# A change to a kernel

A Trainium2 kernel in raw Bass. Each change is traced through the code before it is run; then its result is given, and at the end why.

## The inputs

The reference program's inputs, by name, type and shape:

~~~text
x: float32 [2, 64, 1024]
ctx_4096: float32 [2, 1024, 1024]
L0_xattn_x1_scale: float32 [1]
L0_xattn_x1_zp: float32 [1]
L0_xattn_x2_scale: float32 [1]
L0_xattn_x2_zp: float32 [1]
L0_attn_Wq: float32 [1024, 1024]
L0_attn_Wk: float32 [256, 1024]
L0_attn_Wv: float32 [256, 1024]
L0_attn_Wo: float32 [1024, 1024]
L0_ffn_qweight: int8 [1024, 1024]
L0_ffn_scales: float32 [1024]
L0_ffn_bias: float32 [1024]
L0_ffn_lora_A: float32 [16, 1024]
L0_ffn_lora_B: float32 [1024, 16]
~~~

## The kernel

This version passes the check below. Parts that the changes do not touch are left out, as marked.

~~~python
import struct
from contextlib import ExitStack
import concourse.bass as bass
from concourse import mybir
P = 128
B, T, E = 2, 64, 1024
KT = E // P
HALF = 512
HKV, DH = 8, 32
A, R = 2, 4
G = 4
LORA_R = 16
LORA_SCALE = 2.0
EPS = 1e-5
GROUPS, TG = 4, 32
KEYS = [TG, 2 * TG]
HIGH_BYTE = 0x64
BF16_ONE = 0x3F80
HALF_BASE = 1024.0
HALF_FILL = struct.unpack("<f", bytes([0, HIGH_BYTE, 0, HIGH_BYTE]))[0]
WIDEN = [(0, slice(0, 4)), (0, slice(4, 8)), (1, slice(0, 4)), (1, slice(4, 8))]
FILLS = [(0, 4), (4, 4), (8, 4), (12, 4)]
UNITS = B * KT
# ... lines 24 to 30 left out
ALU = mybir.AluOpType
ACT = mybir.ActivationFunctionType
AX = mybir.AxisListType
PIECES = [(0, 2), (2, 2), (4, 4)]
LAST_PIECES = [slice(0, HALF), slice(HALF, E)]
QUARTER = HALF // 2
OUT_PIECES = [(0, HALF // 2), (HALF // 2, HALF), (HALF + HALF // 2, HALF // 2)]
A_COLS = 2 * LORA_R
WO_PIECES = [(0, 2 * P), (2 * P, 4 * P), (6 * P, 2 * P)]
WO_PAD = 16
def unit(b, k):
    return k * B + b
C_ID, C_COS, C_SIN = 0, P, P + DH
C_ALL = P + 2 * DH
X_PAR, X_ID, X_MASK = E, E + 4, E + 4 + P // 2
X_ALL = X_MASK + T // 2
S1, S2, Z1, Z2 = range(4)
def build(nc, x, ctx_in, ctx_last, consts, wk_in, wv_in, wq_in, wo_in, qwT, aT, bT, bias, scales, out):
    with ExitStack() as es:
        def sb(name, shape, dt):
            return es.enter_context(nc.sbuf_tensor(name, shape, dt))
        def sem(name):
            return es.enter_context(nc.semaphore(name))
        def at(name, address, shape, dt):
            return nc.alloc_sbuf_tensor_at(name, shape, dt, offset=address)
        banks = es.enter_context(nc.psum_tensor("bank", [P, 8 * HALF], F32))
        bank = [banks[:, i * HALF:(i + 1) * HALF] for i in range(8)]
        raw = sb("raw", [P, UNITS * E], F32)
        raw_at = nc.sbuf_base - 4 * UNITS * E
        turned = sb("turned", [P, 4 * E], F32)
        turned_at = nc.sbuf_base - 16 * E
        ctxq = sb("ctxq", [P, UNITS * E], F16)
        ctx_bytes = ctxq[:, :].bitcast(U8).rearrange("p (n two) -> p n two", two=2)
        wq = sb("wq", [P, 2, KT, HALF], F32)
        wq_at = nc.sbuf_base - 4 * KT * E
        wk = sb("wk", [P, KT, R * A * DH], F32)
        wv = sb("wv", [P, KT, R * A * DH], F32)
        cst = sb("cst", [P, C_ALL], F32)
        sc = sb("sc", [P, 9], F32)
        z_u8 = sb("z_u8", [P, 1], U8)
        x_row = sb("x_row", [P, X_ALL], F32)
        xs, par = x_row[:, 0:E], x_row[:, X_PAR:X_ID]
        identb, mask = x_row[:, X_ID:X_MASK].bitcast(BF16), x_row[:, X_MASK:X_ALL].bitcast(BF16)
        x0r = sb("x0r", [P, E], F32)
        x1 = sb("x1", [P, E], F32)
        x1c = sb("x1c", [P, E], F32)
        nrm = sb("nrm", [P, E], F32)
        nT = sb("nT", [P, KT, P], F32)
        y_u8 = sb("y_u8", [P, E], U8)
        warmb = sb("warmb", [P, HALF], BF16)
        q1 = sb("q1", [P, E], BF16)
        q1T = sb("q1T", [P, KT, P], BF16)
# ... lines 83 to 88 left out
        sqsum = sb("sqsum", [P, 3], F32)
        rs = sb("rs", [P, 3, 5], F32)
        rot_tab = sb("rot_tab", [P, 2 * DH], F32)
        rowsum = sb("rowsum", [P, 2], F32)
        warm = sb("warm", [P, 1], F32)
        kr = sb("kr", [P, A * R * DH], F32)
        v2 = sb("v2", [P, A * R * DH], F32)
        kT = sb("kT", [P, 2, A * R * TG], F32)
# ... lines 97 to 117 left out
        att = ctxq[:, :].bitcast(F32)
        sS, eS = (att[:, c0:c0 + 2048].rearrange("p (a r h b k) -> p a r h b k", a=A, r=R, h=2, b=B)
                  for c0 in (0, 2048))
        pT = att[:, 4096:6144].rearrange("p (a r h q) -> p a r h q", a=A, r=R, h=2)
        qr = att[:, 6144:7168]
        rot = att[:, 7168:8192]
        qT = turned[:, 0:E].rearrange("p (a r q) -> p a r q", a=A, r=R)
        x1T = turned[:, 2 * E:3 * E].rearrange("p (k t) -> p k t", k=KT)
        cT = turned[:, E:2 * E].rearrange("p (k t) -> p k t", k=KT)
        base = turned[:, 2 * E:3 * E]
        outs = att[:, 0:E]
        sq_out = rot
        ident = cst[:, C_ID:C_ID + P]
        cos, sin = rot_tab[:, 0:DH], rot_tab[:, DH:2 * DH]
        XT = [None, [bank[0], bank[1]], [bank[2], bank[3], bank[4]]]
        MTP = bank[6]
        XP = [bank[0], bank[1]]
        QP, KP, VP = [bank[6], bank[7]], bank[7], bank[1]
        SCO = [bank[2], bank[3], bank[4], bank[5]]
        score_banks = banks[:, 2 * HALF:6 * HALF].rearrange("p (b h n) -> p b h n", b=B, h=2)
        PTP = [[bank[0], bank[6]], [bank[2], bank[4]]]
        CTP = [[bank[1], bank[0]], [bank[3], bank[5]]]
        WOP = [bank[0], bank[6], bank[7]]
        FFP = [bank[5], bank[7], bank[1]]
        LDP = bank[0]
        LUP = [bank[6], bank[2]]
        s_cst, s_x = sem("ident_ready"), sem("x_params_ident_and_mask_loaded")
        s_tabs = sem("rotary_loaded")
        s_ctx = [sem(f"ctx{c}_loaded") for c in range(KT - 1 + len(LAST_PIECES))]
        s_wq = [sem(f"wq{c}_loaded") for c in range(4)]
        s_wk, s_wv = [sem(f"wk{c}_loaded") for c in range(2)], sem("wv_loaded")
        s_wo = [sem(f"wo{c}_loaded") for c in range(4)]
        s_qw, s_scl, s_bia = sem("qw_loaded"), sem("scales_loaded"), sem("bias_loaded")
        s_aT, s_bT = sem("aT_loaded"), sem("bT_loaded")
        s_out = sem("out_stored")
        s_warm = sem("warm_ready")
        s_wb = sem("keep_warm_operand_ready")
# ... lines 155 to 160 left out
        s_nw = sem("newton_step")
# ... lines 162 to 173 left out
        s_mean = sem("mean_ready")
        s_psum = sem("first_sums_added")
        s_nt = sem("turned")
        s_x1T = sem("x1_turned_in_sbuf")
        s_nT = sem("nT_ready")
        s_sq = sem("squares_summed")
        s_tab = sem("rotation_tables_ready")
        s_q = sem("q_done")
        s_k = sem("k_done")
        s_v = sem("v_done")
        s_v2 = sem("v2_ready")
        s_rp = sem("rotation_products")
        s_rk = sem("rotated")
        s_qT = sem("qT_ready")
        s_kTo, s_kTp = sem("keys_of_own_group_turned"), sem("keys_of_group_ahead_copied")
        s_z = sem("masked_exponentials_zeroed")
        s_pe = sem("even_probabilities_ready")
        s_s = sem("scores_done")
        s_max = sem("rowmax_ready")
        s_sub = sem("scores_shifted")
        s_exp = sem("exp_ready")
        s_pt = sem("exp_transposed")
        s_pT = sem("pT_ready")
        s_c = sem("attention_done")
        s_sum = sem("rowsum_ready")
# ... lines 199 to 213 left out
        def halves():
            return [(h, slice(h * HALF, (h + 1) * HALF)) for h in range(2)]
        def ctx_words(b, k, cols):
            if k < KT - 1:
                return raw[:, unit(b, k) * E + cols.start:unit(b, k) * E + cols.stop]
            half0 = cols.start - cols.start % HALF
            at0 = unit(0, k) * E + B * half0 + b * HALF + cols.start - half0
            width = cols.stop - cols.start
            return raw[:, at0:at0 + width]
        def scores_of(h, a):
            n = KEYS[h]
            return score_banks[:, :, h, a * R * n:(a + 1) * R * n].rearrange("p b (r k) -> p b r k", r=R)
        def of_parity(tile, h, a):
            return tile[:, a, :, h, :, 0:KEYS[h]].rearrange("p r b k -> p b r k")
        def attention(a, b):
            return (cT[:, 4 * a:4 * a + 4, b * T:(b + 1) * T].rearrange("p i (h t) -> p i h t", h=2),
                    CTP[a][b][:, 0:2 * P].rearrange("p (h i t) -> p i h t", h=2, i=G))
        def ffn_out(j):
            at0 = A_COLS if j == 0 else 0
            return FFP[j][:, at0:at0 + OUT_PIECES[j][1]]
        def wide(piece):
            h, ks = piece
            cols = slice(h * HALF, (h + 1) * HALF)
            return qwf[:, ks, cols], qw8[:, ks, cols]
        def fill(engine, c):
            u0, n = FILLS[c]
            words = ctxq[:, u0 * E:(u0 + n) * E].bitcast(F32)
            engine.memset(words, HALF_FILL).then_inc(s_fill[c], 1)
        @block.sync
        def _(sp):
            sp.dma_start(x_row[:, :], x).then_inc(s_x, 16)
            raw_v = raw[:, :].rearrange("p (k b n) -> p k b n", k=KT, b=B)
            last_words = raw[:, B * (KT - 1) * E:]
            for k in range(KT - 1):
                sp.dma_start(raw_v[:, k], ctx_in[k]).then_inc(s_ctx[k], 16)
            for j, cols in enumerate(LAST_PIECES):
                c0, c1 = B * cols.start, B * cols.stop
                sp.dma_start(last_words[:, c0:c1], ctx_last[:, c0:c1]).then_inc(s_ctx[KT - 1 + j], 16)
            for c in range(2):
                ks = slice(4 * c, 4 * c + 4)
                sp.dma_start(wk[:, ks, :], wk_in[:, ks, :]).then_inc(s_wk[c], 16)
            sp.dma_start(cst[:, P:C_ALL], consts).then_inc(s_tabs, 16)
            for c in range(4):
                h, kk = divmod(c, 2)
                ks = slice(4 * kk, 4 * kk + 4)
                sp.dma_start(wq[:, h, ks, :], wq_in[c]).then_inc(s_wq[c], 16)
                if c == 0:
                    sp.dma_start(aTs[:, :, :], aT.rearrange("p (k n) -> p k n", k=KT)).then_inc(s_aT, 16)
                    sp.dma_start(bTs[:, :], bT).then_inc(s_bT, 16)
                if c == 2:
                    sp.dma_start(wv[:, :, :], wv_in).then_inc(s_wv, 16)
            sp.wait_ge(s_u8, B * (KT - 1) + len(LAST_PIECES))
            sp.wait_ge(s_u8a, 1 + 2 * len(LAST_PIECES))
            for c in range(4):
                sp.dma_start(wo[:, 2 * c:2 * c + 2, :], wo_in[c]).then_inc(s_wo[c], 16)
            sp.dma_start(qw_words, qwT.rearrange("(k p) n -> p k n", p=P)).then_inc(s_qw, 16)
            sp.dma_start(bia, bias.partition_broadcast(P)).then_inc(s_bia, 16)
            sp.dma_start(scl, scales.partition_broadcast(P)).then_inc(s_scl, 16)
            for j, (at0, n) in enumerate(OUT_PIECES):
                sp.wait_ge(s_fin, j + 1)
                sp.dma_start(out[:, at0:at0 + n], outs[:, at0:at0 + n]).then_inc(s_out, 16)
            sp.wait_ge(s_out, 16 * len(OUT_PIECES))
        @block.scalar
        def _(act):
            def deviation(i):
                act.wait_ge(s_var, i + 1)
                nc.scalar.activation(rs[:, i, 1:2], rs[:, i, 0:1], ACT.Sqrt).then_inc(s_sd, 1)
            def squares(i):
                if i == 1:
                    act.wait_ge(s_mean, 1)
                    nc.scalar.activation(sq_out, x1[:, :], ACT.Square, bias=mean1,
                                         accum_out=sqsum[:, i:i + 1]).then_inc(s_sq, 1)
                else:
                    act.wait_ge(s_x2, len(WO_PIECES))
                    nc.scalar.activation(sq_out, nrm[:, :], ACT.Square,
                                         accum_out=sqsum[:, i:i + 1]).then_inc(s_sq, 1)
            act.wait_ge(s_warm, 1)
            nc.scalar.activation(warm[:, :], warm[:, :], ACT.Sqrt).then_inc(s_warm, 1)
            act.wait_ge(s_x, 16)
            deviation(0)
            act.wait_ge(s_y, 1)
            nc.scalar.activation(q1[:, :], y_u8[:, :], ACT.Identity, bias=sc[:, 3:4],
                                 accum_out=rowsum[:, 0:1]).then_inc(s_q1, 1)
            act.wait_ge(s_q1t, 1)
            nc.scalar.activation(q1T[:, :, :], XT[1][0][:, :].bitcast(BF16), ACT.Copy).then_inc(s_q1T, 1)
            nc.scalar.activation(ident, identb, ACT.Copy).then_inc(s_cst, 1)
            act.wait_ge(s_fill[3], 1)
            def quantise_second(k, cols):
                u = unit(1, k)
                nc.scalar.activation(ctx_bytes[:, u * E:(u + 1) * E, 0][:, cols], ctx_words(1, k, cols),
                                     ACT.Identity, scale=sc[:, 1:2], bias=par[:, Z2:Z2 + 1]).then_inc(s_u8a, 1)
            act.wait_ge(s_ctx[KT - 2], 16)
            quantise_second(KT - 2, LAST_PIECES[0])
            for j, cols in enumerate(LAST_PIECES):
                act.wait_ge(s_ctx[KT - 1 + j], 16)
                for c0 in (cols.start, cols.start + QUARTER):
                    quantise_second(KT - 1, slice(c0, c0 + QUARTER))
            for j, done in enumerate((1, 3)):
                act.wait_ge(s_nt, done)
                nc.scalar.activation(x1T[:, 4 * j:4 * j + 4, :], XT[1][j][:, :], ACT.Copy).then_inc(s_x1T, 1)
            squares(1)
            deviation(1)
            nc.scalar.activation(warm[:, :], warm[:, :], ACT.Exp).then_inc(s_warm, 1)
            act.wait_ge(s_kTo, 1)
            for g in (1, 3):
                nc.scalar.activation(kT[g * TG:(g + 1) * TG, 0, :], kT[(g - 1) * TG:g * TG, 1, :],
                                     ACT.Copy).then_inc(s_kTp, 1)
            def exponent(a, h):
                act.wait_ge(s_sub, 2 * a + 2 - h)
                nc.scalar.activation(of_parity(eS, h, a), of_parity(sS, h, a), ACT.Exp,
                                     scale=float(DH) ** -0.5).then_inc(s_exp, 1)
            def take_pT(a, h):
                act.wait_ge(s_pt, 2 * a + 2 - h)
                nc.scalar.activation(pT[:, a, :, h, :], PTP[a][h][:, :].rearrange("p (r q) -> p r q", r=R),
                                     ACT.Copy).then_inc(s_pT, 1)
            def take_attention(a, b):
                act.wait_ge(s_c, a + 1)
                nc.scalar.activation(*attention(a, b), ACT.Copy).then_inc(s_cT, 1)
            def take_values():
                act.wait_ge(s_v, 1)
                act.wait_ge(s_nw, 8)
                nc.scalar.activation(v2[:, :], VP[:, 0:2 * P], ACT.Copy, scale=rs[:, 1, 4:5]).then_inc(s_v2, 1)
            def sum_wo(n, k):
                act.wait_ge(s_wo[k // 2], 16)
                if n >= 2:
                    act.wait_ge(s_ws, n - 1)
                nc.scalar.activation(unused[n % 2], wo[:, k, :], ACT.Copy,
                                     accum_out=wo_sum[:, k:k + 1]).then_inc(s_ws, 1)
            exponent(0, 1)
            exponent(0, 0)
            sum_wo(0, 0)
            take_pT(0, 1)
            sum_wo(1, 1)
            sum_wo(2, 2)
            take_values()
            take_pT(0, 0)
            take_attention(0, 0)
            take_attention(0, 1)
            sum_wo(3, 4)
            exponent(1, 1)
            exponent(1, 0)
            sum_wo(4, 5)
            take_pT(1, 1)
            take_pT(1, 0)
            take_attention(1, 0)
            nc.scalar.activation(warm[:, :], warm[:, :], ACT.Sqrt).then_inc(s_warm, 1)
            act.wait_ge(s_qw, 16)
            nc.scalar.activation(*wide(WIDEN[3]), ACT.Copy).then_inc(s_qwf, 1)
            for j, (at0, n) in enumerate(WO_PIECES):
                act.wait_ge(s_nt, len(PIECES) + j + 1)
                nc.scalar.activation(n_hi[:, at0 // P:(at0 + n) // P, :], XT[2][j][:, 0:n], ACT.Copy).then_inc(s_hi, 1)
            squares(2)
            act.wait_ge(s_ff, 1)
            nc.scalar.activation(dn4.rearrange("p (c n) -> p c n", c=4),
                                 FFP[0][:, 0:A_COLS].unsqueeze(1).to_broadcast([P, 4, A_COLS]),
                                 ACT.Copy).then_inc(s_dn, 1)
            deviation(2)
            act.wait_ge(s_ldT, 1)
            nc.scalar.activation(lora[:, :], LDP[:, 0:P], ACT.Copy, scale=LORA_SCALE).then_inc(s_lh, 1)
        @block.gpsimd
        def _(pool):
# ... lines 375 to 380 left out
            for a in range(A):
                nc.gpsimd.memset(eS[:, a, :, 0, :, TG:2 * TG], 0.0).then_inc(s_z, 1)
            pool.wait_ge(s_bT, 16)
            nc.gpsimd.tensor_copy(bF[:, :], bTs[:, :]).then_inc(s_bh, 1)
            pool.wait_ge(s_bh, 1)
            for q in (1, 3):
                rows = slice(q * P // 4, (q + 1) * P // 4)
                nc.gpsimd.tensor_tensor(bF[rows, :], bTs[rows, :], bF[rows, :], ALU.subtract).then_inc(s_bF, 1)
            pool.wait_ge(s_bF, 2)
            def divide_even(a):
                e4 = of_parity(eS, 0, a)
                pool.wait_ge(s_inv, 2 * a + 2)
                nc.gpsimd.tensor_tensor(e4, e4, rinv[:, a, 0].unsqueeze(3).to_broadcast([P, B, R, TG]),
                                        ALU.mult).then_inc(s_pe, 1)
# ... lines 395 to 406 left out
        def _(dve):
            nc.vector.memset(warm[:, :], 1.0).then_inc(s_warm, 1)
            fill(nc.vector, 0)
            def newton(i):
                dve.wait_ge(s_sd, i + 1)
                nc.vector.reciprocal(rs[:, i, 2:3], rs[:, i, 1:2]).then_inc(s_nw, 1)
                dve.wait_ge(s_nw, 4 * i + 1)
                nc.vector.scalar_tensor_tensor(out=rs[:, i, 3:4], in0=rs[:, i, 2:3], scalar=rs[:, i, 0:1],
                                               in1=rs[:, i, 2:3], op0=ALU.mult, op1=ALU.mult).then_inc(s_nw, 1)
                dve.wait_ge(s_nw, 4 * i + 2)
                nc.vector.tensor_scalar(rs[:, i, 3:4], rs[:, i, 3:4], -0.5, 1.5, ALU.mult, ALU.add).then_inc(s_nw, 1)
                dve.wait_ge(s_nw, 4 * i + 3)
                nc.vector.tensor_tensor(rs[:, i, 4:5], rs[:, i, 3:4], rs[:, i, 2:3], ALU.mult).then_inc(s_nw, 1)
                dve.wait_ge(s_nw, 4 * i + 4)
            def turn_and_centre():
                dve.wait_ge(s_x1, len(LAST_PIECES))
                nc.vector.tensor_scalar(mean1, psum[:, 1, 0:1], psum[:, 1, 1:2], -1.0 / E,
                                        ALU.add, ALU.mult).then_inc(s_mean, 1)
                dve.wait_ge(s_nt, 2)
                for j, (k, n) in enumerate(PIECES):
                    dve.wait_ge(s_x1T, 1 if j < 2 else 2)
                    nc.vector.scalar_tensor_tensor(out=nT[:, k:k + n, :], in0=MTP[:, 0:P].unsqueeze(1).to_broadcast([P, n, P]),
                                                   scalar=-1.0 / E, in1=x1T[:, k:k + n, :], op0=ALU.mult,
                                                   op1=ALU.add).then_inc(s_nT, 1)
            def x2_centred(j):
                at0, n = WO_PIECES[j]
                cols = slice(at0, at0 + n)
                skip = 1 if j == 0 else 0
                dve.wait_ge(s_o, j + 1)
                nc.vector.tensor_tensor(nrm[:, cols], WOP[j][:, skip:skip + n], x1c[:, cols], ALU.add).then_inc(s_x2, 1)
            def split_low(j):
                k, n = WO_PIECES[j][0] // P, WO_PIECES[j][1] // P
                dve.wait_ge(s_hi, j + 1)
                nc.vector.tensor_tensor(n_lo[:, k:k + n, :], XT[2][j][:, 0:n * P].rearrange("p (k t) -> p k t", k=n),
                                        n_hi[:, k:k + n, :], ALU.subtract).then_inc(s_lo, 1)
            def variance(i):
                dve.wait_ge(s_sq, i)
                nc.vector.tensor_scalar(rs[:, i, 0:1], sqsum[:, i:i + 1], 1.0 / E, EPS,
                                        ALU.mult, ALU.add).then_inc(s_var, 1)
# ... lines 446 to 450 left out
            dve.wait_ge(s_mv, 1)
            nc.vector.tensor_scalar(rs[:, 0, 0:1], mv[:, 1:2], EPS, None, ALU.add).then_inc(s_var, 1)
            nc.vector.reciprocal(sc[:, 0:2], par[:, S1:S2 + 1])
            nc.vector.tensor_copy(z_u8[:, :], par[:, Z1:Z1 + 1])
            nc.vector.tensor_tensor(sc[:, 2:3], par[:, S1:S1 + 1], par[:, S2:S2 + 1], ALU.mult)
            nc.vector.tensor_scalar(sc[:, 4:5], par[:, Z2:Z2 + 1], HALF_BASE, None, ALU.add).then_inc(s_sc, 1)
            dve.wait_ge(s_sc, 1)
            nc.vector.tensor_scalar(sc[:, 3:4], z_u8[:, :], -1.0, None, ALU.mult)
# ... lines 459 to 471 left out
            def quantise(b, k, cols):
                u = unit(b, k)
                to = ctx_bytes[:, u * E:(u + 1) * E, 0]
                nc.vector.tensor_scalar(to[:, cols], ctx_words(b, k, cols), sc[:, 1:2], par[:, Z2:Z2 + 1],
                                        ALU.mult, ALU.add).then_inc(s_u8, 1)
# ... lines 477 to 480 left out
            for k in range(KT - 1):
# ... lines 482 to 486 left out
                if k % 2 == 0:
                    dve.wait_ge(s_fill[k // 2], 1)
                for b in range(B if k < KT - 2 else 1):
                    quantise(b, k, slice(0, E))
            quantise(1, KT - 2, LAST_PIECES[1])
            for j, cols in enumerate(LAST_PIECES):
                dve.wait_ge(s_ctx[KT - 1 + j], 16)
                quantise(0, KT - 1, cols)
            dve.wait_ge(s_x0r, 1)
            for j, cols in enumerate(LAST_PIECES):
                dve.wait_ge(s_xp, j + 1)
                nc.vector.scalar_tensor_tensor(out=x1[:, cols], in0=XP[j][:, 0:cols.stop - cols.start], scalar=sc[:, 2:3],
                                               in1=x0r[:, cols], op0=ALU.mult, op1=ALU.add,
                                               accum_out=psum[:, 1, j:j + 1]).then_inc(s_x1, 1)
            turn_and_centre()
            variance(1)
            newton(1)
            dve.wait_ge(s_tabs, 16)
            nc.vector.tensor_scalar(rot_tab[:, :], cst[:, C_COS:C_COS + 2 * DH], rs[:, 1, 4:5], None,
                                    ALU.mult).then_inc(s_tab, 1)
            def rotate(n, src, dst, tmp, heads):
                s4 = src.rearrange("p (h d) -> p h d", d=DH)
                d3 = dst.rearrange("p (h d) -> p h d", d=DH)
                t3 = tmp.rearrange("p (h d) -> p h d", d=DH)
                hd = DH // 2
                nc.vector.tensor_tensor(d3, s4, cos.unsqueeze(1).to_broadcast([P, heads, DH]), ALU.mult)
                nc.vector.tensor_tensor(t3[:, :, 0:hd], s4[:, :, hd:DH],
                                        sin[:, 0:hd].unsqueeze(1).to_broadcast([P, heads, hd]), ALU.mult)
                nc.vector.tensor_tensor(t3[:, :, hd:DH], s4[:, :, 0:hd],
                                        sin[:, hd:DH].unsqueeze(1).to_broadcast([P, heads, hd]),
                                        ALU.mult).then_inc(s_rp, 1)
                dve.wait_ge(s_rp, n + 1)
                nc.vector.tensor_tensor(dst, dst, tmp, ALU.add).then_inc(s_rk, 1)
# ... lines 520 to 522 left out
            dve.wait_ge(s_rk, 1)
            nc.vector.transpose(kT[:, 1, :], kr[:, :]).then_inc(s_kTo, 1)
            def turn_queries(a):
                dve.wait_ge(s_rk, a + 2)
                nc.vector.transpose(qT[:, a].rearrange("p r q -> p (r q)"),
                                    qr[:, a * HALF:(a + 1) * HALF]).then_inc(s_qT, 1)
            dve.wait_ge(s_q, 1)
            rotate(1, QP[0][:, :], qr[:, 0:HALF], rot[:, 0:HALF], 16)
            turn_queries(0)
            def row_sum(k):
                dve.wait_ge(s_wo[k // 2], 16)
                nc.vector.tensor_reduce(wo_sum[:, k:k + 1], wo[:, k, :], AX.X, ALU.add).then_inc(s_wsv, 1)
            def shift(a, h):
                n = 2 * a + 2 - h
                dve.wait_ge(s_s, a + 1)
                s4, top = scores_of(h, a), rmax[:, a, h]
                nc.vector.tensor_reduce(top, s4, AX.X, ALU.max).then_inc(s_max, 1)
                dve.wait_ge(s_max, n)
                nc.vector.tensor_tensor(of_parity(sS, h, a), s4, top.unsqueeze(3).to_broadcast([P, B, R, KEYS[h]]),
                                        ALU.subtract).then_inc(s_sub, 1)
            def probabilities(a, h):
                n = 2 * a + 2 - h
                e4 = of_parity(eS, h, a)
                dve.wait_ge(s_exp, n)
                nc.vector.tensor_reduce(rsum[:, a, h], e4, AX.X, ALU.add).then_inc(s_sum, 1)
                dve.wait_ge(s_sum, n)
                nc.vector.reciprocal(rinv[:, a, h], rsum[:, a, h]).then_inc(s_inv, 1)
                if h == 1:
                    dve.wait_ge(s_inv, n)
                    nc.vector.tensor_tensor(e4, e4, rinv[:, a, h].unsqueeze(3).to_broadcast([P, B, R, KEYS[h]]),
                                            ALU.mult).then_inc(s_p, 1)
            shift(0, 1)
            shift(0, 0)
            probabilities(0, 1)
            probabilities(0, 0)
            dve.wait_ge(s_q, 2)
            rotate(2, QP[1][:, :], qr[:, HALF:E], rot[:, HALF:E], 16)
            turn_queries(1)
            row_sum(3)
            shift(1, 1)
            shift(1, 0)
            probabilities(1, 1)
            probabilities(1, 0)
            row_sum(6)
            row_sum(7)
            dve.wait_ge(s_c, 2)
            nc.vector.tensor_copy(*attention(1, 1)).then_inc(s_cTd, 1)
            dve.wait_ge(s_o, 1)
            nc.vector.tensor_scalar(mean[:, 2:3], WOP[0][:, 0:1], -1.0 / E, mean1,
                                    ALU.mult, ALU.add).then_inc(s_mean, 1)
            dve.wait_ge(s_mean, 2)
            nc.vector.tensor_scalar(x1c[:, :], x1[:, :], mean[:, 2:3], None, ALU.add).then_inc(s_x1c, 1)
            dve.wait_ge(s_x1c, 1)
            x2_centred(0)
            x2_centred(1)
            def residual(x2_pieces, c0, c1):
                dve.wait_ge(s_x2, x2_pieces)
                nc.vector.scalar_tensor_tensor(out=base[:, c0:c1], in0=nrm[:, c0:c1], scalar=mean[:, 2:3],
                                               in1=bia[:, c0:c1], op0=ALU.subtract, op1=ALU.add).then_inc(s_x2b, 1)
            split_low(0)
            dve.wait_ge(s_bia, 16)
# ... lines 584 to 594 left out
            def scaled(j):
                at0, n = OUT_PIECES[j]
                cols = slice(at0, at0 + n)
                dve.wait_ge(s_ff, j + 1)
                nc.vector.scalar_tensor_tensor(out=outs[:, cols], in0=ffn_out(j), scalar=rs[:, 2, 4:5],
                                               in1=scl[:, cols], op0=ALU.mult, op1=ALU.mult).then_inc(s_t, 1)
            def final(j):
                at0, n = OUT_PIECES[j]
                cols = slice(at0, at0 + n)
                dve.wait_ge(s_t, j + 1)
                dve.wait_ge(s_xl, 1 if at0 + n <= HALF else 2)
                nc.vector.tensor_tensor(outs[:, cols], outs[:, cols], base[:, cols], ALU.add).then_inc(s_fin, 1)
            def add_lora(h):
                cols = slice(h * HALF, (h + 1) * HALF)
                dve.wait_ge(s_x2b, h + 1)
                dve.wait_ge(s_lu, h + 1)
                nc.vector.scalar_tensor_tensor(out=base[:, cols], in0=LUP[h][:, :], scalar=rs[:, 2, 4:5],
                                               in1=base[:, cols], op0=ALU.mult, op1=ALU.add).then_inc(s_xl, 1)
# ... lines 613 to 621 left out
        def _(pe):
            def keep_warm(n, spare):
                for _ in range(n):
                    nc.tensor.matmul(spare[:, 0:HALF], warmb[:, 0:P], warmb[:, :], start=True, stop=True)
# ... lines 626 to 636 left out
            for k in range(KT):
                last = nc.tensor.transpose(q1p[:, k * P:(k + 1) * P], q1[:, k * P:(k + 1) * P], identb)
            last.then_inc(s_q1t, 1)
            keep_warm(WARM_B, bank[7])
            pe.wait_ge(s_q1T, 1)
            pe.wait_ge(s_parts, 2)
            def cross(k, j, c0, c1):
                at = c0 - LAST_PIECES[j].start
                for n, lhsT in enumerate((lambda toks: shift_parts[:, 0, :], lambda toks: shift_parts[:, 1, :],
                                          lambda toks: q1T[:, k, toks])):
                    for b in range(B):
                        toks = slice(b * T, (b + 1) * T)
                        at0 = unit(b, k) * E
                        last = nc.tensor.matmul(XP[j][toks, at:at + c1 - c0], lhsT(toks), ctxq[:, at0 + c0:at0 + c1],
                                                start=(k == 0 and n == 0),
                                                stop=(k == KT - 1 and n == 2 and c1 == LAST_PIECES[j].stop))
                return last
# ... lines 654 to 662 left out
            for j, cols in enumerate(LAST_PIECES):
                pe.wait_ge(s_u8, B * (KT - 1) + 1 + j)
                for q in range(2):
                    pe.wait_ge(s_u8a, 2 + 2 * j + q)
                    c0 = cols.start + q * QUARTER
                    last = cross(KT - 1, j, c0, c0 + QUARTER)
                last.then_inc(s_xp, 1)
            pe.wait_ge(s_cst, 1)
            def transpose_x1(j):
                pe.wait_ge(s_x1, j + 1)
                for m in range(4):
                    last = nc.tensor.transpose(XT[1][j][:, m * P:(m + 1) * P], x1[:, (4 * j + m) * P:(4 * j + m + 1) * P],
                                               ident)
                last.then_inc(s_nt, 1)
            def spread_sums(j):
                last = nc.tensor.matmul(MTP[:, 0:P], psum[:, 1, j:j + 1].to_broadcast([P, P]), ident,
                                        start=(j == 0), stop=(j == 1))
                if j == 1:
                    last.then_inc(s_nt, 1)
            def project(dst, weight, k0, k1):
                for k in range(k0, k1):
                    last = nc.tensor.matmul(dst, nT[:, k, :], weight(k), start=(k == 0), stop=(k == KT - 1))
                return last
            def queries(a, k0, k1):
                return project(QP[a][:, :], lambda k: wq[:, a, k, :], k0, k1)
            def values(k0, k1):
                return project(VP[:, 0:2 * P], lambda k: wv[:, k, :], k0, k1)
            def scores(a):
                for r in range(R):
                    for g in range(GROUPS):
                        h, rows = g % 2, slice(g * TG, (g + 1) * TG)
                        c0 = (a * R + r) * KEYS[h]
                        head = slice((a * R + r) * TG, (a * R + r + 1) * TG)
                        keys = kT[rows, :, head] if h == 1 else kT[rows, 1, head]
                        last = nc.tensor.matmul(SCO[g][:, c0:c0 + KEYS[h]], qT[rows, a, r, :], keys,
                                                start=False, stop=True, skip_group_check=True)
                last.then_inc(s_s, 1)
            def transpose_exp(a, h):
                if h == 1:
                    pe.wait_ge(s_p, a + 1)
                else:
                    pe.wait_ge(s_z, A)
                    pe.wait_ge(s_pe, a + 1)
                for r in range(R):
                    block = eS[:, a, r, h].rearrange("p b k -> p (b k)")
                    last = nc.tensor.transpose(PTP[a][h][:, r * P:(r + 1) * P], block, ident)
                last.then_inc(s_pt, 1)
            def attend(a):
                pe.wait_ge(s_pT, 2 * a + 2)
                for r in range(R):
                    head = slice(a * P + r * DH, a * P + (r + 1) * DH)
                    for b in range(B):
                        rows = slice(b * T, (b + 1) * T)
                        last = nc.tensor.matmul(CTP[a][b][r * DH:(r + 1) * DH, 0:2 * P], v2[rows, head],
                                                pT[rows, a, r].rearrange("p h q -> p (h q)"),
                                                start=True, stop=True, skip_group_check=True)
                last.then_inc(s_c, 1)
            def output(a, j, k0, k1):
                at0, n = WO_PIECES[j]
                row0 = WO_PAD + at0
                if j == 0:
                    pe.wait_ge(s_wsv, 1 + 2 * a)
                    pe.wait_ge(s_ws, 3 + 2 * a)
                    row0, n = row0 - 1, n + 1
                for i in range(k0, k1):
                    k = 4 * a + (0, 2, 1, 3)[i]
                    if a == 1 and j == 0 and i == 0:
                        pe.wait_ge(s_cT, 3)
                        pe.wait_ge(s_cTd, 1)
                    last = nc.tensor.matmul(WOP[j][:, 0:n], cT[:, k, :], wo_row[:, k, row0:row0 + n],
                                            start=(k == 0), stop=(k == KT - 1))
                if 4 * a + k1 == KT:
                    last.then_inc(s_o, 1)
            def transpose_x2(j):
                k, n = WO_PIECES[j][0] // P, WO_PIECES[j][1] // P
                pe.wait_ge(s_x2, j + 1)
                for m in range(n):
                    last = nc.tensor.transpose(XT[2][j][:, m * P:(m + 1) * P], nrm[:, (k + m) * P:(k + m + 1) * P],
                                               ident)
                last.then_inc(s_nt, 1)
            transpose_x1(0)
            spread_sums(0)
# ... lines 745 to 748 left out
            for j, (k, n) in enumerate(PIECES[0:2]):
                pe.wait_ge(s_nT, j + 1)
                project(KP[:, 0:2 * P], lambda k: wk[:, k, :], k, k + n)
            pe.wait_ge(s_wk[1], 16)
            pe.wait_ge(s_nT, 3)
            project(KP[:, 0:2 * P], lambda k: wk[:, k, :], 4, KT).then_inc(s_k, 1)
            pe.wait_ge(s_wq[0], 16)
            queries(0, 0, 4)
            pe.wait_ge(s_wq[1], 16)
            queries(0, 4, KT).then_inc(s_q, 1)
            pe.wait_ge(s_rk, 1)
            pe.wait_ge(s_wq[2], 16)
            queries(1, 0, 3)
            pe.wait_ge(s_wv, 16)
            values(0, 1)
            pe.wait_ge(s_kTp, 2)
            pe.wait_ge(s_qT, 1)
            scores(0)
            queries(1, 3, 4)
            pe.wait_ge(s_wq[3], 16)
            queries(1, 4, 6)
            values(1, 3)
            queries(1, 6, 7)
            transpose_exp(0, 1)
            queries(1, 7, KT).then_inc(s_q, 1)
            values(3, KT).then_inc(s_v, 1)
            transpose_exp(0, 0)
            pe.wait_ge(s_v2, 1)
            attend(0)
            pe.wait_ge(s_qT, 2)
            scores(1)
            pe.wait_ge(s_cT, 2)
            for c in range(2):
                pe.wait_ge(s_wo[c], 16)
            output(0, 1, 0, 4)
            output(0, 2, 0, 1)
            transpose_exp(1, 1)
            output(0, 2, 1, 3)
            transpose_exp(1, 0)
            output(0, 2, 3, 4)
            output(0, 0, 0, 1)
            attend(1)
            output(0, 0, 1, 4)
            for c in (2, 3):
                pe.wait_ge(s_wo[c], 16)
            output(1, 0, 0, 4)
            output(1, 1, 0, 4)
            transpose_x2(0)
            output(1, 2, 0, 2)
            transpose_x2(1)
            output(1, 2, 2, 4)
            def product(n, src, j, k0, k1):
                at0, cols = OUT_PIECES[j]
                first = at0 if j == 0 else at0 + A_COLS
                width = cols + A_COLS if j == 0 else cols
                for k in range(k0, k1):
                    last = nc.tensor.matmul(FFP[j][:, 0:width], src[:, k, :], qwa[:, k, first:first + width],
                                            start=(n == 0 and k == 0), stop=(n == 1 and k == KT - 1))
                if n == 1 and k1 == KT:
                    last.then_inc(s_ff, 1)
            pe.wait_ge(s_qwf, 4)
            pe.wait_ge(s_aF, 2)
# ... lines 811 to 821 left out
            pe.wait_ge(s_dn, 1)
            nc.tensor.transpose(LDP[:, 0:P], dn4, ident).then_inc(s_ldT, 1)
            product(0, n_hi, 1, 2, KT)
            pe.wait_ge(s_bF, 2)
            pe.wait_ge(s_lora, 1)
            for h, cols in halves():
                nc.tensor.matmul(LUP[h][:, :], lora[:, :], bF[:, cols], start=True, stop=True).then_inc(s_lu, 1)
            product(1, n_lo, 1, 0, KT)
            product(0, n_hi, 2, 0, KT)
            product(1, n_lo, 2, 0, KT)
def _rope_tables(np):
    f = np.float32
    inv = (f(1.0) / f(500000.0) ** (np.arange(0, DH, 2, dtype=f) / f(DH))).astype(f)
    wavelen = f(2.0 * np.pi) / inv
    ctx_len, hi, lo, factor = 2048, 4.0, 1.0, 32.0
    cut_lo, cut_hi = ctx_len / hi, ctx_len / lo
    base = np.where(wavelen > cut_hi, inv / f(factor), inv).astype(f)
    smooth = (f(ctx_len) / wavelen - f(lo)) / f(hi - lo)
    smoothed = (f(1.0) - smooth) * base / f(factor) + smooth * base
    medium = ~(wavelen < cut_hi) & ~(wavelen > cut_lo)
    inv = np.where(medium, smoothed, base).astype(f)
    ang = np.arange(T, dtype=f)[:, None] * inv[None, :]
    c, s = np.cos(ang).astype(f), np.sin(ang).astype(f)
    return np.concatenate([c, c], 1), np.concatenate([-s, s], 1)
def kernel(**inputs):
    import numpy as _np
    import concourse.bacc as _bacc
    from concourse import mybir as _mybir
    from concourse.bass_utils import run_bass_kernel_spmd as _run
    f = _np.float32
    cos, sin = _rope_tables(_np)
    mask = _np.where(_np.tril(_np.ones((TG, TG), bool)), f(0), f(-1e30)).astype(f)
    mask = _np.concatenate([_np.zeros_like(mask), mask], 1)
    consts = _np.concatenate([_np.tile(t, (B, 1)) for t in (cos, sin)], 1)
    mask = (_np.tile(mask, (GROUPS, 1)).view(_np.uint32) >> 16).astype(_np.uint16).view(f)
    ident = (_np.eye(P, dtype=_np.uint16) * _np.uint16(BF16_ONE)).view(f)
    def rows(n):
        return _np.asarray(inputs[n])
    params = _np.stack([_np.broadcast_to(rows("L0_xattn_" + n).reshape(1), (P,))
                        for n in ("x1_scale", "x2_scale", "x1_zp", "x2_zp")], 1)
    perm = _np.arange(E).reshape(A, R, G, DH).transpose(0, 2, 1, 3).reshape(-1)
    def by_tile(w):
        return w.reshape(KT, P, -1).transpose(1, 0, 2)
    by_k = rows("ctx_4096").reshape(B, KT, P, E).transpose(1, 2, 0, 3)
    arrays = {
        "x": _np.concatenate([rows("x").reshape(P, E), params, ident, mask], 1),
        "ctx": by_k[0:KT - 1],
        "ctx_last": _np.concatenate([by_k[KT - 1][:, :, cols].reshape(P, -1) for cols in LAST_PIECES], 1),
        "consts": consts,
        "wk": by_tile(rows("L0_attn_Wk").T),
        "wv": by_tile(rows("L0_attn_Wv").T),
        "wq": rows("L0_attn_Wq").T.reshape(2, 4, P, 2, HALF).transpose(3, 0, 2, 1, 4).reshape(4, P, 4, HALF),
        "wo": rows("L0_attn_Wo").T[perm].reshape(4, 2, P, E).transpose(0, 2, 1, 3),
        "qwT": _np.ascontiguousarray(rows("L0_ffn_qweight").T).view(_np.int32),
        "aT": rows("L0_ffn_lora_A").T.reshape(KT, P, LORA_R).transpose(1, 0, 2).reshape(P, KT * LORA_R),
        "bT": _np.tile(rows("L0_ffn_lora_B").T, (P // LORA_R, 1)),
        "bias": rows("L0_ffn_bias").reshape(E),
        "scales": rows("L0_ffn_scales").reshape(E),
    }
    arrays = {k + "_dram": _np.ascontiguousarray(v) for k, v in arrays.items()}
    nc = _bacc.Bacc("TRN2", target_bir_lowering=False, num_devices=1)
    args = [nc.dram_tensor(k, v.shape, _mybir.dt.from_np(v.dtype), kind="ExternalInput").ap()
            for k, v in arrays.items()]
    out = nc.dram_tensor("out_dram", (P, E), F32, kind="ExternalOutput").ap()
    build(nc, *args, out)
    r = _run(nc, [arrays], core_ids=[0])
    return r.results[0]["out_dram"].reshape(B, T, E)
~~~

## The check

Each version is built for the chip and then run in the instruction-level simulator with its race detector on. The run must end, and the outputs must be finite and agree with the reference within bounds. A version can fail by a data race, a semaphore race, a deadlock, NaN or inf, wrong values, a read of memory that it has not written, or a refusal by the build. The simulator fills memory that was never written with NaN and refuses most reads of bytes that still belong to an earlier tile. The race detector takes semaphore waits and drains, with what follows from them, as order. Queue order serves between TensorE's matmuls and transposes, except in the row-tile case below; on another engine it does not order a compute instruction's write after an earlier compute instruction's read, whatever the distance. It also counts as data races, when nothing orders them, two engines on one PSUM bank and 32-partition quadrant, reads included; two matmuls from different row tiles of one tiling mode into one bank and quadrant; and two Pool instructions in which different Q7 cores both read or both write the same 16 partitions, the cores being counted from each operand's start partition. A wait on an engine's compute instruction covers its earlier compute instructions. Most reads of SBUF or PSUM bytes last written under another tensor's name are refused, padding included.

## Change 1, to the kernel above

~~~diff
--- before.py
+++ after.py
@@ -40,12 +40,11 @@
 WO_PAD = 16
 def unit(b, k):
     return k * B + b
-C_ID, C_COS, C_SIN = 0, P, P + DH
-C_ALL = P + 2 * DH
 X_PAR, X_ID, X_MASK = E, E + 4, E + 4 + P // 2
-X_ALL = X_MASK + T // 2
+X_ROT = X_MASK + T // 2
+X_ALL = X_ROT + 2 * DH
 S1, S2, Z1, Z2 = range(4)
-def build(nc, x, ctx_in, ctx_last, consts, wk_in, wv_in, wq_in, wo_in, qwT, aT, bT, bias, scales, out):
+def build(nc, x, ctx_in, ctx_last, wk_in, wv_in, wq_in, wo_in, qwT, aT, bT, bias, scales, out):
     with ExitStack() as es:
         def sb(name, shape, dt):
             return es.enter_context(nc.sbuf_tensor(name, shape, dt))
@@ -65,12 +64,12 @@
         wq_at = nc.sbuf_base - 4 * KT * E
         wk = sb("wk", [P, KT, R * A * DH], F32)
         wv = sb("wv", [P, KT, R * A * DH], F32)
-        cst = sb("cst", [P, C_ALL], F32)
+        ident = sb("ident", [P, P], F32)[:, :]
         sc = sb("sc", [P, 9], F32)
         z_u8 = sb("z_u8", [P, 1], U8)
         x_row = sb("x_row", [P, X_ALL], F32)
         xs, par = x_row[:, 0:E], x_row[:, X_PAR:X_ID]
-        identb, mask = x_row[:, X_ID:X_MASK].bitcast(BF16), x_row[:, X_MASK:X_ALL].bitcast(BF16)
+        identb, mask = x_row[:, X_ID:X_MASK].bitcast(BF16), x_row[:, X_MASK:X_ROT].bitcast(BF16)
         x0r = sb("x0r", [P, E], F32)
         x1 = sb("x1", [P, E], F32)
         x1c = sb("x1c", [P, E], F32)
@@ -127,12 +126,11 @@
         base = turned[:, 2 * E:3 * E]
         outs = att[:, 0:E]
         sq_out = rot
-        ident = cst[:, C_ID:C_ID + P]
         cos, sin = rot_tab[:, 0:DH], rot_tab[:, DH:2 * DH]
         XT = [None, [bank[0], bank[1]], [bank[2], bank[3], bank[4]]]
         MTP = bank[6]
         XP = [bank[0], bank[1]]
-        QP, KP, VP = [bank[6], bank[7]], bank[7], bank[1]
+        QP, KP, VP = [bank[6], bank[7]], bank[7], bank[1][:, HALF // 2:HALF]
         SCO = [bank[2], bank[3], bank[4], bank[5]]
         score_banks = banks[:, 2 * HALF:6 * HALF].rearrange("p (b h n) -> p b h n", b=B, h=2)
         PTP = [[bank[0], bank[6]], [bank[2], bank[4]]]
@@ -142,7 +140,6 @@
         LDP = bank[0]
         LUP = [bank[6], bank[2]]
         s_cst, s_x = sem("ident_ready"), sem("x_params_ident_and_mask_loaded")
-        s_tabs = sem("rotary_loaded")
         s_ctx = [sem(f"ctx{c}_loaded") for c in range(KT - 1 + len(LAST_PIECES))]
         s_wq = [sem(f"wq{c}_loaded") for c in range(4)]
         s_wk, s_wv = [sem(f"wk{c}_loaded") for c in range(2)], sem("wv_loaded")
@@ -180,8 +177,8 @@
         s_tab = sem("rotation_tables_ready")
         s_q = sem("q_done")
         s_k = sem("k_done")
-        s_v = sem("v_done")
-        s_v2 = sem("v2_ready")
+        s_v = sem("v_half_done")
+        s_v2 = sem("v2_half_ready")
         s_rp = sem("rotation_products")
         s_rk = sem("rotated")
         s_qT = sem("qT_ready")
@@ -252,12 +249,11 @@
             for c in range(2):
                 ks = slice(4 * c, 4 * c + 4)
                 sp.dma_start(wk[:, ks, :], wk_in[:, ks, :]).then_inc(s_wk[c], 16)
-            sp.dma_start(cst[:, P:C_ALL], consts).then_inc(s_tabs, 16)
             for c in range(4):
                 h, kk = divmod(c, 2)
                 ks = slice(4 * kk, 4 * kk + 4)
                 sp.dma_start(wq[:, h, ks, :], wq_in[c]).then_inc(s_wq[c], 16)
-                if c == 0:
+                if c == 1:
                     sp.dma_start(aTs[:, :, :], aT.rearrange("p (k n) -> p k n", k=KT)).then_inc(s_aT, 16)
                     sp.dma_start(bTs[:, :], bT).then_inc(s_bT, 16)
                 if c == 2:
@@ -329,10 +325,11 @@
             def take_attention(a, b):
                 act.wait_ge(s_c, a + 1)
                 nc.scalar.activation(*attention(a, b), ACT.Copy).then_inc(s_cT, 1)
-            def take_values():
-                act.wait_ge(s_v, 1)
+            def take_values(a):
+                act.wait_ge(s_v, a + 1)
                 act.wait_ge(s_nw, 8)
-                nc.scalar.activation(v2[:, :], VP[:, 0:2 * P], ACT.Copy, scale=rs[:, 1, 4:5]).then_inc(s_v2, 1)
+                heads = slice(a * P, (a + 1) * P)
+                nc.scalar.activation(v2[:, heads], VP[:, heads], ACT.Copy, scale=rs[:, 1, 4:5]).then_inc(s_v2, 1)
             def sum_wo(n, k):
                 act.wait_ge(s_wo[k // 2], 16)
                 if n >= 2:
@@ -342,16 +339,17 @@
             exponent(0, 1)
             exponent(0, 0)
             sum_wo(0, 0)
+            sum_wo(1, 1)
             take_pT(0, 1)
-            sum_wo(1, 1)
+            take_values(0)
+            take_pT(0, 0)
             sum_wo(2, 2)
-            take_values()
-            take_pT(0, 0)
             take_attention(0, 0)
             take_attention(0, 1)
-            sum_wo(3, 4)
+            take_values(1)
             exponent(1, 1)
             exponent(1, 0)
+            sum_wo(3, 4)
             sum_wo(4, 5)
             take_pT(1, 1)
             take_pT(1, 0)
@@ -501,8 +499,7 @@
             turn_and_centre()
             variance(1)
             newton(1)
-            dve.wait_ge(s_tabs, 16)
-            nc.vector.tensor_scalar(rot_tab[:, :], cst[:, C_COS:C_COS + 2 * DH], rs[:, 1, 4:5], None,
+            nc.vector.tensor_scalar(rot_tab[:, :], x_row[:, X_ROT:X_ALL], rs[:, 1, 4:5], None,
                                     ALU.mult).then_inc(s_tab, 1)
             def rotate(n, src, dst, tmp, heads):
                 s4 = src.rearrange("p (h d) -> p h d", d=DH)
@@ -558,11 +555,11 @@
             dve.wait_ge(s_q, 2)
             rotate(2, QP[1][:, :], qr[:, HALF:E], rot[:, HALF:E], 16)
             turn_queries(1)
-            row_sum(3)
             shift(1, 1)
             shift(1, 0)
             probabilities(1, 1)
             probabilities(1, 0)
+            row_sum(3)
             row_sum(6)
             row_sum(7)
             dve.wait_ge(s_c, 2)
@@ -685,17 +682,19 @@
                 return last
             def queries(a, k0, k1):
                 return project(QP[a][:, :], lambda k: wq[:, a, k, :], k0, k1)
-            def values(k0, k1):
-                return project(VP[:, 0:2 * P], lambda k: wv[:, k, :], k0, k1)
+            def values(a, k0, k1):
+                heads = slice(a * P, (a + 1) * P)
+                return project(VP[:, heads], lambda k: wv[:, k, heads], k0, k1)
             def scores(a):
                 for r in range(R):
-                    for g in range(GROUPS):
-                        h, rows = g % 2, slice(g * TG, (g + 1) * TG)
-                        c0 = (a * R + r) * KEYS[h]
-                        head = slice((a * R + r) * TG, (a * R + r + 1) * TG)
-                        keys = kT[rows, :, head] if h == 1 else kT[rows, 1, head]
-                        last = nc.tensor.matmul(SCO[g][:, c0:c0 + KEYS[h]], qT[rows, a, r, :], keys,
-                                                start=False, stop=True, skip_group_check=True)
+                    head = slice((a * R + r) * TG, (a * R + r + 1) * TG)
+                    for half in (slice(0, P // 2), slice(P // 2, P)):
+                        for g in range(GROUPS):
+                            h, rows = g % 2, slice(g * TG, (g + 1) * TG)
+                            c0 = (a * R + r) * KEYS[h]
+                            keys = kT[rows, :, head] if h == 1 else kT[rows, 1, head]
+                            last = nc.tensor.matmul(SCO[g][half, c0:c0 + KEYS[h]], qT[rows, a, r, half], keys,
+                                                    start=False, stop=True, skip_group_check=True)
                 last.then_inc(s_s, 1)
             def transpose_exp(a, h):
                 if h == 1:
@@ -708,6 +707,7 @@
                     last = nc.tensor.transpose(PTP[a][h][:, r * P:(r + 1) * P], block, ident)
                 last.then_inc(s_pt, 1)
             def attend(a):
+                pe.wait_ge(s_v2, a + 1)
                 pe.wait_ge(s_pT, 2 * a + 2)
                 for r in range(R):
                     head = slice(a * P + r * DH, a * P + (r + 1) * DH)
@@ -760,20 +760,17 @@
             pe.wait_ge(s_wq[2], 16)
             queries(1, 0, 3)
             pe.wait_ge(s_wv, 16)
-            values(0, 1)
+            values(0, 0, 4)
             pe.wait_ge(s_kTp, 2)
             pe.wait_ge(s_qT, 1)
             scores(0)
             queries(1, 3, 4)
             pe.wait_ge(s_wq[3], 16)
-            queries(1, 4, 6)
-            values(1, 3)
-            queries(1, 6, 7)
+            queries(1, 4, KT).then_inc(s_q, 1)
             transpose_exp(0, 1)
-            queries(1, 7, KT).then_inc(s_q, 1)
-            values(3, KT).then_inc(s_v, 1)
+            values(0, 4, KT).then_inc(s_v, 1)
             transpose_exp(0, 0)
-            pe.wait_ge(s_v2, 1)
+            values(1, 0, KT).then_inc(s_v, 1)
             attend(0)
             pe.wait_ge(s_qT, 2)
             scores(1)
@@ -852,7 +849,7 @@
     cos, sin = _rope_tables(_np)
     mask = _np.where(_np.tril(_np.ones((TG, TG), bool)), f(0), f(-1e30)).astype(f)
     mask = _np.concatenate([_np.zeros_like(mask), mask], 1)
-    consts = _np.concatenate([_np.tile(t, (B, 1)) for t in (cos, sin)], 1)
+    rotary = _np.concatenate([_np.tile(t, (B, 1)) for t in (cos, sin)], 1)
     mask = (_np.tile(mask, (GROUPS, 1)).view(_np.uint32) >> 16).astype(_np.uint16).view(f)
     ident = (_np.eye(P, dtype=_np.uint16) * _np.uint16(BF16_ONE)).view(f)
     def rows(n):
@@ -864,10 +861,9 @@
         return w.reshape(KT, P, -1).transpose(1, 0, 2)
     by_k = rows("ctx_4096").reshape(B, KT, P, E).transpose(1, 2, 0, 3)
     arrays = {
-        "x": _np.concatenate([rows("x").reshape(P, E), params, ident, mask], 1),
+        "x": _np.concatenate([rows("x").reshape(P, E), params, ident, mask, rotary], 1),
         "ctx": by_k[0:KT - 1],
         "ctx_last": _np.concatenate([by_k[KT - 1][:, :, cols].reshape(P, -1) for cols in LAST_PIECES], 1),
-        "consts": consts,
         "wk": by_tile(rows("L0_attn_Wk").T),
         "wv": by_tile(rows("L0_attn_Wv").T),
         "wq": rows("L0_attn_Wq").T.reshape(2, 4, P, 2, HALF).transpose(3, 0, 2, 1, 4).reshape(4, P, 4, HALF),
~~~

### Trace

1. Hunks in diff order.
- `cst` goes and `ident` becomes its own [P, 128] fp32 tensor. The rotary tables move to `x_row[:, X_ROT:X_ALL]`, with `consts` dropped from `build`.
- `VP` becomes `bank[1][:, 256:512]`.
- `s_tabs` and its DMA go. `s_v` and `s_v2` now count halves.
- The `aTs`/`bTs` loads move from c == 0 to c == 1.
- `take_values(a)` copies 128 columns. The ACT order changes: `sum_wo(1, 1)` comes before `take_pT(0, 1)`, `take_values(0)` before `take_pT(0, 0)`, `take_values(1)` after both attention copies, and `sum_wo(3, 4)` after the exponents.
- DVE scales the tables from `x_row` without `s_tabs`, and `row_sum(3)` moves after `probabilities(1, 0)`.
- PE: `values(a, k0, k1)` works per half, `scores` is split into two 64-query halves, `attend` waits for `s_v2`, and the main order changes.
- Host: `rotary` is appended to `x`, and `consts` is removed.

2. Rotary tables. `X_MASK` = 1024+4+64 = 1092, `X_ROT` = 1092+32 = 1124, `X_ALL` = 1188. The host row is 1024+4+64+32+64 = 1188 words, so the widths agree. One DMA fills the row and raises `s_x` to 16. Does DVE have that in order before `rot_tab`? Its own `s_x` wait is in left-out lines. However, `turn_and_centre` waits for `s_x1T`, and ACT raises that after `act.wait_ge(s_x, 16)`, which gives the order. `rot_tab` is still [P, 64] from a [P, 64] source. Nothing else printed uses `cst` or `s_tabs`.

3. `ident`. ACT writes it with `activation(ident, identb, ACT.Copy)` and raises `s_cst`. PE waits for `s_cst` before its first fp32 transpose. The name is a [P, P] access pattern, used the same way in matmuls and transposes.

4. The later `aTs`/`bTs` loads keep `s_aT` and `s_bT`, each with one increment of 16. Pool waits `s_bT` before it reads, so a delay alone changes nothing. Pool's `divide_even` comes after that wait, but the DMA depends on no compute result, so no cycle forms.

5. `scores` halves. For a = 0, g = 0 and r = 0, `SCO[0][0:64, 0:32]` takes `qT[0:32, a, 0, 0:64]`, then the next half goes to partitions 64 to 127. Each bank `SCO[g]` receives only row tile g, so do two row tiles share a bank? Banks 2, 3, 4 and 5 stay one per g, so they do not. Each (half, bank, column) cell is written once, as before, and start=False adds to what the bank holds. M = 64 covers whole quadrants, so the has_written bits touched are the same set. The mask seeding is in left-out lines, and this hunk does not alter it.

6. Row-sum order. `output(0, 0, 0, 1)` waits `s_wsv` >= 1 and `s_ws` >= 3. ACT has sums 0, 1 and 2 before `take_attention(0, 0)`. DVE has `row_sum(3)` after `probabilities(1, 0)`, which needs `s_exp` = 4, and ACT reaches that after `take_values(1)`. PE issues scores(1) before this output, so the inputs exist and no cycle arises. For a = 1, 3 and 5 are needed: rows 3, 6, 7 and sums 0 to 4 provide them. `sum_wo(3, 4)` waits `s_ws` >= 2, met by its own earlier work. The place of `unused` is in left-out lines.

7. Progress through the first half. PE: `values(0, 0, 4)`, scores(0), queries(1) to `s_q` = 2, `transpose_exp(0, 1)`, `values(0, 4, KT)` giving `s_v` = 1, `transpose_exp(0, 0)`, `values(1, 0, KT)` giving `s_v` = 2, attend(0).
ACT: `take_pT(0, 1)` waits `s_pt` >= 1, `take_values(0)` waits `s_v` >= 1, and `take_pT(0, 0)` waits `s_pt` >= 2. All of these increments come before attend(0), so no deadlock.

8. Zero region in bank 1. `values(0)` starts at k = 0, and the work between its k = 3 and k = 4 touches banks 2 to 5, 7 and 6. No start falls in bank 1 there, so the sum is kept. `values(1)` has start=True at k = 0, which clears bits of the whole bank but leaves the data of columns 256:384, and that group is complete. attend(0) starts on columns 0:256 and clears bits only, so the finished `values(1)` data stays for ACT. Values stay right as numbers.

9. Bank 1 between engines. `take_values(0)` reads `VP[:, 0:128]`, bank 1 columns 256:384 on all partitions, once `s_v` >= 1. Meanwhile PE continues: `transpose_exp(0, 0)` writes bank 0, then `values(1, 0, KT)` writes bank 1 columns 384:512 on all four quadrants. What makes PE hold `values(1)` until the ACT read has finished?
The candidate waits after `s_v` = 1 are `pe.wait_ge(s_z, A)` and `pe.wait_ge(s_pe, a + 1)` in `transpose_exp(0, 0)`. `s_pe` = 1 comes from Pool `divide_even(0)`, which waits `s_inv` >= 2. DVE raises that after `s_exp` >= 2, and ACT raises that in `exponent(0, 0)`. On ACT, `exponent(0, 0)` precedes `sum_wo(0, 0)`, `sum_wo(1, 1)`, `take_pT(0, 1)` and `take_values(0)`. The chain therefore covers nothing as late as `take_values(0)`.
The wait that covers the read, `pe.wait_ge(s_v2, a + 1)`, stands in attend(0), after `values(1)` was issued.

10. Could the opposite order hold, with the read after `values(1)`? `take_values(0)` asks only for `s_v` >= 1, met before `values(1)` begins, and its `s_nw` wait is long met. So neither direction is ordered. Disjoint columns do not help: the Trainium skill's PSUM page says that two engines on one bank and quadrant collide at any address, a TensorE write against a ScalarE read included. Before the change both heads' products finished before the one `s_v`, and PE waited `s_v2` before touching bank 1 again.

11. Remaining places. `take_values(1)` reads bank 1 after `s_c` >= 1, when attend(0) has finished. PE's next bank 1 writer is `FFP[2]`, behind attend(1)'s `s_v2` >= 2. The early `s_q` = 2 lets DVE read bank 7 while PE writes banks 6, 1 and 0. Bank 7's next writer `output(0, 2, 0, 1)` is behind `s_qT` >= 2. attend(0) itself writes bank 1 after `s_v2` >= 1 and bank 0 after `s_pT` >= 2.

12. Weighing. Tables, counts, bits and progress all hold. The one fault is the unordered pair in step 9: ACT's read of bank 1 for values half 0, and PE's `values(1, 0, KT)` writes to that bank on the same quadrants. It lacks order on every schedule, and the race detector counts it. The forecast is a data race, in the form of a PSUM bank conflict.

Verdict before the run: it fails with a data race (chance of passing: 3 in 100).

### Result

The version failed with a data race.

~~~text
PsumBankConflict: PSUM bank conflict (core 0): Activation READ(bank) and the earlier PE WRITE(bank) both use PSUM bank 1, partitions 0-31, and nothing orders them: the earlier instruction is PE instruction #220 and engine Activation is only synchronized with PE instructions through #208.
Prior Instruction I-696 :  PE Matmult out=[dt.float32@bank_set+896:[[4096, 128], [1, 128]]] in=[dt.float32@wv_set+1920:[[2048, 128], [1, 128]], dt.float32@nT_set+896:[[1024, 128], [1, 128]]] start_tensor_calc=False stop_tensor_calc=True tile_size=(128, 128) tile_position=(0, 0)  update:S[v_half_done]++1
Current Instruction I-136 : ACT Activation wait:S[newton_step]>=8 out=[dt.float32@v2_set:[[256, 128], [1, 128]]] in=[dt.float32@bank_set+768:[[4096, 128], [1, 128]], 0, dt.float32@rs_set+9:[[15, 128], [1, 1]], 0] func=ActivationFunctionType.Copy  update:S[v2_half_ready]++1
~~~

## Trying a fix

Step 9 found it: PE #220 (I-696) ends `values(1, 0, KT)` at `bank_set+896`; ACT I-136, `take_values(0)`, reads `+768`, ordered only through #208, which ends `values(0, 4, KT)`. PE must await `s_v2` >= 1 before `values(1, 0, KT)`; `attend(0)` waits too late.

~~~diff
--- before.py
+++ after.py
@@ -771,4 +771,5 @@
             values(0, 4, KT).then_inc(s_v, 1)
             transpose_exp(0, 0)
+            pe.wait_ge(s_v2, 1)
             values(1, 0, KT).then_inc(s_v, 1)
             attend(0)
~~~

The first `s_v2` increment completes the ACT read, so every write of `values(1)` follows it. No cycle forms: `take_values(0)` needs `s_v` >= 1 and, through `take_pT(0, 1)`, `s_pt` >= 1, both raised earlier by PE. `take_values(1)` follows `s_c` >= 1, so its read is clear of `attend(0)`. The remaining risk is a left-out line that relies on the old `s_v` count or on the place of `unused`; a pass is likely. Chance of passing: 88 in 100.

The patched version passed the check.

The run confirms that the wait orders PE's second-half writes after ACT's read; the patched version was not run on a chip. It cures the fault. It gives up the overlap of `values(1, 0, KT)` with the first copy and keeps both halves. The same wait before `transpose_exp(0, 0)` would also serve, but would hold those transposes too. Soundness of the left-out lines rests on the pass, and no hunk was run alone.

## Why change 1 failed

The deciding rule is in the message and in the Trainium skill's PSUM page: two engines may not share a bank and quadrant at once, even at disjoint columns. If the accesses overlap, that page gives an error and mostly wrong data for the reader, so a chip is exposed too (not run).

The trace in hindsight. The forecast was right, and steps 9 and 10 decided it. Step 5 left the mask seeding and step 6 left the place of `unused` to left-out lines; neither bears on the fault. The first result confirms the missing order of step 9 but says nothing of later accesses. That the changed order, counts and rotary load are sound is supported by the patched version, which keeps them and passes.

To carry over. When one PSUM result is split into halves with separate semaphores, check that the copy of the first half and TensorE's writes of the second are ordered, in either direction, if both halves lie in one bank and quadrant; disjoint columns give no protection. The same holds for any two engines on one bank and quadrant, two reads included.
